# Masked cross-attention followed by a top-2 routed mixture of eight experts

A Trainium2 kernel in raw Bass, and a series of changes to it. Each change is traced through the code, then its result is given.

The attention runs over NG = 8 groups of heads: the tensor engine writes scores into `sc` and `sc1`, the scalar engine exponentiates them into `p0` and `p1`, and value products gather in `av` before they are folded through the two `turn` banks and normalised into `attn`. Two blocks of four token tiles then pass through `post` steps 0 to 3, which give the residual `x1`, the router's choice and each token's slot. The Pool engine sends rows to `slots` by indirect DMA; each expert takes its rows (the first two experts are gathered on chip), runs two layers on weights split into high and low parts, and its results are scattered into `results`. These are read back as `yk`, weighted and added to `x1` in `fin`. Five queues run side by side, ordered only by named semaphores with counted waits.

## The inputs

The reference program's inputs, by name, type and shape:

~~~text
x: float32 [2, 512, 128]
ctx_1024: float32 [2, 154, 128]
g_xattn: float32 [1]
g_ffn: float32 [1]
L0_xattn_Wq: float32 [128, 128]
L0_xattn_Wk: float32 [128, 128]
L0_xattn_Wv: float32 [128, 128]
L0_xattn_Wo: float32 [128, 128]
L0_ffn_Wr: float32 [128, 8]
L0_ffn_W1: float32 [8, 128, 512]
L0_ffn_b1: float32 [8, 512]
L0_ffn_W2: float32 [8, 512, 128]
L0_ffn_b2: float32 [8, 128]
~~~

## The kernel

This version passes the check below. Parts that the changes do not touch are left out, as marked.

~~~python
from contextlib import ExitStack
import concourse.bass as bass
from concourse import mybir
F32 = mybir.dt.float32
F32R = mybir.dt.float32r
BF16 = mybir.dt.bfloat16
F16 = mybir.dt.float16
U32 = mybir.dt.uint32
ALU = mybir.AluOpType
ACT = mybir.ActivationFunctionType
AX = mybir.AxisListType
P = 128
B, S, D = 2, 512, 128
C = 154
H, HD = 16, 8
T = B * S
NT = T // P
QT = S // P
C1 = C - P
CP = P + 32
Q1 = S - P
E, F = 8, 512
FC = F // P
TOPK = 2
CAP = max(1, int(T * 1.25 / E))
SLOTS = TOPK * CAP
ST = -(-SLOTS // P)
LAST = SLOTS - (ST - 1) * P
ROW = 132
SCALE = float(HD) ** -0.5
NEG = -1e30
EPS = 1e-5
FAR = 8192.0
NG = 4 * B
VW = 32
SPLIT_FIRST = 4
ON_CHIP = 2
PRODUCTS = ((0, 0), (0, 1), (1, 0))
def groups_of_heads(qt):
    if qt == 0:
        return [(4 * n, 4, P) for n in range(4)]
    return [(0, 3, C), (3, 3, C), (6, 3, C), (9, 3, C), (12, 2, C), (14, 2, C)]
def build(nc, x, ctxT, gx, gf, wqT, wkT, wvT, woT, wr, w1, b1T, w2, b2T, out):
    with ExitStack() as stack:
        def sb(name, shape, dt=F32):
            return stack.enter_context(nc.sbuf_tensor(name, shape, dt))
        def psum(name, shape, dt=F32):
            return stack.enter_context(nc.psum_tensor(name, shape, dt))
        def sem(name):
            return stack.enter_context(nc.semaphore(name))
        slots = nc.dram_tensor("slots", (E * SLOTS, ROW), F32, kind="Internal").ap()
        results = nc.dram_tensor("results", (TOPK * T, D), F32, kind="Internal").ap()
        X = sb("X", [P, NT, D])
        CT = sb("CT", [P, B, P + 4 * 32])
        WQ, WK, WV, WO = (sb(n, [P, D]) for n in ("WQ", "WK", "WV", "WO"))
        WR = sb("WR", [P, E])
# ... lines 57 to 60 left out
        G = sb("G", [P, 2])
# ... lines 62 to 121 left out
        WOT = wo_wr[:, 0:D]
        WRC = wo_wr[:, D:D + E]
        WOR = sb("WOR", [P, E])
# ... lines 125 to 165 left out
        y = p1[:, :, :].rearrange("p t (n d) -> p t n d", d=D)
        gelu_first = sb("gelu_first", [P, 1])
        yT = sb("yT", [P, 2, ST * P])
        result_of = sb("result_of", [P, E, ST], U32)
        yk = xn_all[:, :].rearrange("p (n k d) -> p n k d", k=TOPK, n=NT)
        fin = X
        sc = psum("sc", [P, 4, 512])
        sc1 = psum("sc1", [P, 512])
        av = psum("av", [P, 512])
        turn = [psum(f"turn{n}", [P, 512]) for n in range(2)]
        x_in = [sem(f"x_in{b}") for b in range(B)]
        ctx_in, ctx_rep, wk_in, wv_in, wq_in, wo_in, small_in = (
            sem(n) for n in ("ctx_in", "ctx_rep", "wk_in", "wv_in", "wq_in", "wo_in", "small_in"))
# ... lines 179 to 210 left out
        h_ps, h_ready, h_split = sem("h_ps"), sem("h_ready"), sem("h_split")
        yT_ps, yT_ready, y_ps, y_ready = sem("yT_ps"), sem("yT_ready"), sem("y_ps"), sem("y_ready")
        back = [sem(f"back{n}") for n in range(2)]
        padded, result_rows = sem("padded"), sem("result_rows")
        yk_in = [sem(f"yk_in{n}") for n in range(4)]
        weights_ready, second_ready = sem("weights_ready"), sem("second_ready")
        fin_ready, stored = sem("fin_ready"), sem("stored")
        x_d = x.rearrange("(n p) d -> p n d", p=P)
        out_d = out.rearrange("(n p) d -> p n d", p=P)
        res_d = results.rearrange("(n p k) d -> p n (k d)", p=P, k=TOPK)
        blocks = ((0, QT), (QT, NT))
        NPIECES = 4
        BESIDE = [(5, 0, 0), (6, 0, 2)]
        BEHIND = [(5, 0, 1), (6, 0, 3)]
        ROUTER = {2: "weights", 3: 0, 5: 1}
        maxima_todo = [(b, qt, *h) for b in range(B) for i in range(4) for qt in range(QT)
                       for h in groups_of_heads(qt) if h[0] // 4 == i]
        shares = (7, 8, 6, 6, 6, 5, 5, 1)
        maxima_first = maxima_todo[:shares[0]]
        FIRST_HEADS = 6
        def maxima_beside(g, n):
            todo = maxima_todo[sum(shares[:g + 1]):sum(shares[:g + 2])]
            cut = (0, 1, 2, 3, 4, 5, None) if g else (0, 1, 2, 4, 5, 6, None)
            return todo[cut[n]:cut[n + 1]]
# ... lines 235 to 244 left out
        def fold_use(g):
            return sum(t[0] != "pack" for t in turns[:turns.index(("fold", g)) + 1])
        block = stack.enter_context(nc.Block())
        @block.sync
        def _(sp):
            sp.dma_start(X[:, 0:QT, :], x_d[:, 0:QT, :]).then_inc(x_in[0], 16)
            sp.dma_start(CT[:, :, 0:C], ctxT[:, :, 0:C]).then_inc(ctx_in, 16)
            sp.dma_start(CT[:, :, C:CP], ctxT[:, :, 0:CP - C]).then_inc(ctx_in, 16)
            sp.dma_start(X[:, QT:NT, :], x_d[:, QT:NT, :]).then_inc(x_in[1], 16)
            sp.dma_start(WV[:, :], wvT).then_inc(wv_in, 16)
            sp.wait_ge(zero_ready, 1)
            sp.dma_start(slots.rearrange("(p n) r -> p n r", p=P),
                         slot0[:, :].unsqueeze(1).to_broadcast([P, E * SLOTS // P, ROW])).then_inc(laid, 16)
            sp.dma_start(results.rearrange("(p n) d -> p n d", p=P),
                         zeros[:, :].unsqueeze(1).to_broadcast([P, TOPK * T // P, D])).then_inc(laid, 16)
            sp.dma_start(G[:, 0:1], gx.partition_broadcast(P)).then_inc(small_in, 16)
            sp.dma_start(G[:, 1:2], gf.partition_broadcast(P)).then_inc(small_in, 16)
            sp.dma_start(WR[:, :], wr).then_inc(small_in, 16)
            sp.dma_start(B1[:, :, :], b1T).then_inc(small_in, 16)
            sp.dma_start(WO[:, :], woT).then_inc(wo_in, 16)
            sp.dma_start(B2[:, :], b2T).then_inc(wo_in, 16)
            for e in range(E):
                if 2 <= e < SPLIT_FIRST:
                    sp.wait_ge(w_split, e - 1)
                if e == SPLIT_FIRST:
                    sp.wait_ge(pv_done, NG - 1)
                if e == SPLIT_FIRST + 2:
                    sp.wait_ge(pv_done, NG)
                sp.dma_start(w1_whole(e), w1[e]).then_inc(w_in[e], 16)
                sp.dma_start(w2_whole(e), w2[e].rearrange("(c p) d -> p c d", p=P)).then_inc(w_in[e], 16)
            sp.wait_ge(sent, 16 * NT * TOPK)
            sp.wait_ge(xsT_ps, ON_CHIP)
            for e in (ON_CHIP, *range(ON_CHIP), *range(ON_CHIP + 1, E)):
                r = slice(0, ROW) if e >= ON_CHIP else slice(D, ROW)
                full = slots[e * SLOTS:e * SLOTS + (ST - 1) * P, r].rearrange("(n p) r -> p n r", p=P)
                sp.dma_start(xs[:, e, 0:ST - 1, r], full).then_inc(xs_in[e], 16)
                sp.dma_start(xs[0:LAST, e, ST - 1, r],
                             slots[e * SLOTS + (ST - 1) * P:(e + 1) * SLOTS, r]).then_inc(xs_in[e], 16)
            for n in range(2):
                sp.wait_ge(back[n], 16 * E // 2 * ST)
            n = NT // NPIECES
            for c in range(NPIECES):
                sp.dma_start(yk[:, n * c:n * c + n].rearrange("p n k d -> p n (k d)"),
                             res_d[:, n * c:n * c + n, :]).then_inc(yk_in[c], 16)
            for c in range(NPIECES):
                sp.wait_ge(fin_ready, c + 1)
                sp.dma_start(out_d[:, n * c:n * c + n, :], fin[:, n * c:n * c + n, :]).then_inc(stored, 16)
            sp.wait_ge(stored, 16 * NPIECES)
        @block.gpsimd
        def _(pool):
            steps = [0]
            def step(ins):
                steps[0] += 1
                ins.then_inc(pool_step, 1)
                pool.wait_ge(pool_step, steps[0])
# ... lines 300 to 309 left out
            pool.affine_select(out=head_mask[:, :, :], in_=head_mask[:, :, :], compare_op=ALU.is_ge,
                               fill=0.0, base=HD - 1, pattern=[[HD, 4], [32, 4]],
                               channel_multiplier=-1).then_inc(consts1, 1)
            step(pool.memset(minus_raw[:, :, :], 0.0))
            step(pool.affine_select(out=minus_raw[:, :, :], in_=minus_raw[:, :, :], compare_op=ALU.not_equal,
# ... lines 315 to 322 left out
            def root(tiles, n):
                pool.wait_ge(var_ready, n)
                nc.gpsimd.tensor_tensor(rstd[:, slice(*tiles)], mean_var[:, slice(*tiles), 1],
                                        half[:, slice(*tiles)], ALU.pow).then_inc(rstd_ready, 1)
# ... lines 327 to 357 left out
            for j in range(4):
                m = mask_k1[32 * j:32 * j + 32, :]
                step(pool.affine_select(out=m, in_=m, compare_op=ALU.is_ge, fill=NEG, base=0,
                                        pattern=[[1, 32]], channel_multiplier=-1))
            pool.memset(ones[:, :], 1.0).then_inc(consts3, 1)
            pool.wait_ge(k_packed, 4)
            for b in range(B):
                pool.tensor_tensor(k1[:, b], k_pack[:, :, b, P:CP].unsqueeze(2).to_broadcast([P, 4, 4, 32]),
                                   block_mask[:, :].unsqueeze(1).unsqueeze(3).to_broadcast([P, 4, 4, 32]),
                                   ALU.mult).then_inc(k_ready, 1)
            pool.memset(upto[:, :], 1.0).then_inc(upto_cleared, 1)
            keys_for_max(1, 0)
# ... lines 370 to 382 left out
            pool.iota(rows[:, :, D], pattern=[[TOPK * P, NT]], base=0, channel_multiplier=TOPK,
                      allow_small_or_imprecise_dtypes=True).then_inc(consts3, 1)
            def split_weights(n):
                e = n // 2
                pool.wait_ge(w_in[e], 32)
                w, part = ((w1_whole(e), w1_part[:, e]), (w2_whole(e), w2_part(e)))[n % 2]
                step(pool.tensor_copy(part[:, 0], w))
                last = pool.tensor_tensor(part[:, 1], w, part[:, 0], ALU.subtract)
                if n % 2:
                    last.then_inc(w_split, 1)
            def later_keys(g):
                pool.wait_ge(sc_free, 3 * g + 2)
                m = p0[:, g % 2, :, 0:P]
                pool.affine_select(out=m, in_=m, compare_op=ALU.is_ge, fill=0.0, base=0,
                                   pattern=[[0, 4], [1, P]], channel_multiplier=-1).then_inc(masked, 1)
            def send(k, t):
                pool.wait_ge(slot_ready, k + 1)
                pool.wait_ge(rows_ready, 1 if k == 0 else 2 + t - QT)
                for c in range(TOPK * t, TOPK * t + TOPK):
                    nc.gpsimd.indirect_dma_start(
                        out=slots, out_offset=bass.IndirectOffsetOnAxis(ap=slot_of[:, c:c + 1], axis=0),
                        in_=rows[:, t, :], in_offset=None,
                        bounds_check=E * SLOTS - 1, oob_is_err=False).then_inc(sent, 16)
            for g in range(NG):
                if g == NG - 1:
                    root(blocks[0], 3)
                    pool.wait_ge(laid, 32)
                    pool.wait_ge(consts3, 2)
                    send(0, 0)
                later_keys(g)
                if g < SPLIT_FIRST:
                    split_weights(2 * g)
                    split_weights(2 * g + 1)
            for t in range(1, QT):
                send(0, t)
            root(blocks[1], 4)
            for t in range(QT, NT):
                send(1, t)
            for e in range(E):
                pool.wait_ge(result_rows, 2 * e + 2)
                pool.wait_ge(y_ready, e + 1)
                for n in range(ST):
                    m = P if n < ST - 1 else LAST
                    nc.gpsimd.indirect_dma_start(
                        out=results, out_offset=bass.IndirectOffsetOnAxis(ap=result_of[0:m, e, n:n + 1], axis=0),
                        in_=y[0:m, e % 2, n, :], in_offset=None,
                        bounds_check=TOPK * T - 1, oob_is_err=False).then_inc(back[e % 2], 16)
        @block.scalar
        def _(act):
# ... lines 432 to 440 left out
            def turned_rows(b):
                act.wait_ge(xnT_ps, b + 1)
                act.activation(xnT[:, b, :], sc[:, b, :], ACT.Copy).then_inc(xnT_ready, 1)
            def high_queries(b):
                act.wait_ge(q_ps, b + 1)
                act.activation(qT[:, 0, b, :], (sc[:, 2, :], sc1[:, :])[b], ACT.Copy).then_inc(q_high, 1)
            turned_rows(0)
            high_queries(0)
# ... lines 449 to 466 left out
            def pack(g):
                act.wait_ge(q_packed_ps, g + 1)
                act.activation(q_pack[:, g % 4, g // 4, :], turn[turns.index(("pack", g)) % 2][:, :],
                               ACT.Copy).then_inc(q_packed, 1)
# ... lines 471 to 474 left out
            def high_weights(e):
                act.wait_ge(w_in[e], 32)
                act.activation(w1_part[:, e, 0], w1_whole(e), ACT.Copy)
                act.activation(w2_part(e)[:, 0], w2_whole(e), ACT.Copy).then_inc(w_high, 1)
            def copy_values(g):
                act.wait_ge(pv_done, g + 1)
                if g >= 2:
                    act.wait_ge(turn_full, fold_use(g - 2))
                act.activation(oT[:, g % 2, :], av[:, :], ACT.Copy).then_inc(oT_ready, 1)
            for g in range(NG):
                t = g % 2
                if g >= 2:
                    act.wait_ge(pv_done, g - 1)
                for pair in range(2):
                    heads = slice(2 * pair, 2 * pair + 2)
                    act.wait_ge(sc_full, 3 * g + pair + 1)
                    act.activation(p0[:, t, heads, :], sc[:, heads, :], ACT.Exp,
                                   scale=SCALE).then_inc(sc_free, 1)
                act.wait_ge(sc_full, 3 * g + 3)
                act.activation(p1[:, t, :], sc1[:, 0:Q1], ACT.Exp, scale=SCALE).then_inc(sc_free, 1)
                if g + 1 < NG:
                    pack(g + 1)
                if g >= 1:
                    copy_values(g - 1)
            def normalised(k):
                act.wait_ge(shift_ready, 1)
                for t in range(*blocks[k]):
                    act.activation(rows[:, t, 0:D], x1[:, t, :], ACT.Identity, bias=shift[:, t:t + 1],
                                   scale=rstd[:, t:t + 1]).then_inc(rows_ready, 1)
            def high_of_rows(k):
                tiles = slice(*blocks[k])
                act.wait_ge(rows_ready, 1 + k * QT)
                act.activation(rows_part[:, 0, tiles, :], rows[:, tiles, 0:D], ACT.Copy).then_inc(rows_high, 1)
            def exp_of_difference(k):
                tiles = slice(*blocks[k])
                act.wait_ge(diff_ready, k + 1)
                act.activation(ediff[:, tiles], diff[:, tiles], ACT.Exp).then_inc(ediff_ready, 1)
            high_of_rows(0)
            copy_values(NG - 1)
            exp_of_difference(0)
            for e in range(SPLIT_FIRST, E):
                high_weights(e)
            normalised(1)
            high_of_rows(1)
            exp_of_difference(1)
            def high_rows(e):
                act.wait_ge(xsT_ps, e + 1)
                if e >= 2:
                    act.wait_ge(h_ps, FC * (e - 1))
                act.activation(xsT[:, e % 2, 0, :], gathered(e), ACT.Copy).then_inc(xsT_high, 1)
            def add_bias(e):
# ... lines 526 to 532 left out
            def hidden(e):
                if e >= 2:
                    act.wait_ge(h_split, 2 * e - 2)
                for c in range(FC):
                    act.wait_ge(h_ps, FC * e + c + 1)
                    act.activation(hT[:, e % 2, c, :], sc[:, c, 0:SLOTS], ACT.Gelu,
                                   bias=B1[:, e, c:c + 1]).then_inc(h_ready, 1)
            for e in range(ON_CHIP):
                high_rows(e)
# ... lines 542 to 552 left out
            n = NT // NPIECES
            act.wait_ge(weights_ready, 1)
            for c in range(NPIECES):
                act.wait_ge(yk_in[c], 16)
# ... lines 557 to 560 left out
        def _(pe):
            uses, full = [0], [0]
            occupied = [None, None]
            def bank(reader=None):
                n = uses[0] % 2
                uses[0] += 1
                if occupied[n]:
                    pe.wait_ge(*occupied[n])
                if reader is None:
                    full[0] += 1
                    reader = (turn_free, full[0])
                occupied[n] = reader
                return turn[n]
# ... lines 574 to 603 left out
            def maxima(todo):
                for b, qt, h0, nh, keys in todo:
                    ps = bank()
                    use_of["maxima", 4 * b + h0 // 4] = full[0]
                    if h0 % 4 + nh > 4:
                        use_of["maxima", 4 * b + h0 // 4 + 1] = full[0]
                    o = ps[:, 0:nh * keys].rearrange("p (h k) -> p h k", h=nh)
                    mm = pe.matmul(o, qT[:, 0, b, qt * P:qt * P + P], kTr[:, b, h0:h0 + nh, 0:keys],
                                   start=True, stop=(qt >= 2), skip_group_check=True)
                    if qt == 0:
                        mm = pe.matmul(o, identb[:, :], mask_q[:, 0:nh, :], start=False, stop=True,
                                       skip_group_check=True)
                    if qt == 1:
                        mm = pe.matmul(o[:, :, P:C], identb[:, :], mask_q[:, 0:nh, 0:C1], start=False,
                                       stop=True, skip_group_check=True)
                    mm.then_inc(turn_full, 1)
# ... lines 620 to 657 left out
            def last_values(g):
                b, i = divmod(g, 4)
                pe.matmul(av[:, P:S], v1[:, b, i].rearrange("p j d -> p (j d)"), p1[:, g % 2, :],
                          start=False, stop=True, skip_group_check=True).then_inc(pv_done, 1)
            def fold_parts(g):
                pe.wait_ge(oT_ready, g + 1)
# ... lines 664 to 667 left out
                use_of["fold", g] = full[0]
            def fill(ps, n):
                for _ in range(n):
                    pe.matmul(ps, identb[:, :], mask_q[:, :, :].rearrange("p h k -> p (h k)"), start=True, stop=True,
                              skip_group_check=True)
            def post(k, n):
                tiles = range(*blocks[k])
                here = range(len(tiles))
                if n == 0:
                    pe.wait_ge(turn_free, use_of["fold", tiles[0] // QT * 4 + 3])
                    ps = bank()
                    for c, t in zip(here, tiles):
                        mm = pe.transpose(ps[:, c * P:c * P + P],
                                          attn[:, t % QT].rearrange("p i j d -> p (i j d)"), identf[:, :])
                if n == 1:
                    pe.wait_ge(turn_free, use_of[0, k])
                    pe.wait_ge(router_ready, 2 + k)
                    ps = bank()
                    for c, t in zip(here, tiles):
                        q = t % QT * P
                        mm = pe.matmul(ps[:, c * E:c * E + E], attnT[:, q:q + P], WOR[:, :],
                                       start=(c == 0), stop=True, skip_group_check=True)
                if n == 2:
                    pe.wait_ge(turn_free, use_of[0, k])
                    pe.wait_ge(wo_in, 32)
                    ps = bank()
                    for c, t in zip(here, tiles):
                        q = t % QT * P
                        mm = pe.matmul(ps[:, c * D:c * D + D], attnT[:, q:q + P], WO[:, :],
                                       start=(c == 0), stop=True, skip_group_check=True)
                if n == 3:
                    pe.wait_ge(consts3, 2)
                    ps = bank()
                    w = TOPK * E
                    behind = range(tiles[0])
                    for u in behind:
                        pe.matmul(ps[:, 0:len(tiles) * w].rearrange("p (t c) -> p t c", c=w), ones[:, :],
                                  onehot[:, u].rearrange("p k e -> p (k e)").unsqueeze(1)
                                  .to_broadcast([P, len(tiles), w]), start=(u == 0), stop=False,
                                  skip_group_check=True)
                    pe.wait_ge(onehot_ready, k + 1)
                    mm = pe.matmul(ps[:, 0:len(tiles) * w], upto[:, :],
                                   onehot[:, slice(*blocks[k])].rearrange("p t k e -> p (t k e)"),
                                   start=not behind, stop=False, skip_group_check=True)
                    for c, u in zip(here, tiles[:-1]):
                        later = len(tiles) - 1 - c
                        mm = pe.matmul(ps[:, (c + 1) * w:len(tiles) * w].rearrange("p (t c) -> p t c", c=w),
                                       ones[:, :], onehot[:, u].rearrange("p k e -> p (k e)").unsqueeze(1)
                                       .to_broadcast([P, later, w]), start=False, stop=True,
                                       skip_group_check=True)
                mm.then_inc(turn_full, 1)
                use_of[n, k] = full[0]
            def router(part):
                ps = bank()
                if part == "weights":
                    pe.wait_ge(wo_in, 32)
                    pe.wait_ge(small_in, 64)
                    pe.wait_ge(centre_ready, 1)
                    pe.transpose(ps[:, 0:D], WO[:, :], identf[:, :])
                    mm = pe.matmul(ps[:, D:D + E], centre[:, :], WR[:, :], start=True, stop=True,
                                   skip_group_check=True)
                else:
                    pe.wait_ge(router_ready, 1)
                    for t in range(QT):
                        mm = pe.matmul(ps[:, t * E:t * E + E], xnT[:, part, t * P:t * P + P], WRC, start=(t == 0),
                                       stop=True, skip_group_check=True)
                    if part == 0:
                        mm = pe.matmul(ps[:, QT * E:QT * E + E], WOT, WRC, start=False, stop=True,
                                       skip_group_check=True)
                mm.then_inc(turn_full, 1)
            def pack(g):
                b, i = divmod(g, 4)
                ps = bank((q_packed, g + 1))
                pack_dims(b, i, ps[:, :])
                pe.wait_ge(turn_free, use_of["maxima", g])
                pack_maxima(i, ps).then_inc(q_packed_ps, 1)
# ... lines 744 to 774 left out
            for g in range(NG + 2):
# ... lines 776 to 810 left out
                if g in ROUTER:
                    router(ROUTER[g])
            def gather_on_chip(e, k):
                ps = gathered(e)
                pe.wait_ge(rows_split, k + 1)
                pe.wait_ge(sel_ready, 1 if k == 0 else e + 2)
                if k == 0:
                    pe.wait_ge(sc_free, 3 * NG)
                    pe.wait_ge(oT_ready, NG)
                for t in range(*blocks[k]):
                    for part in range(2):
                        mm = pe.matmul(ps, rows_part[:, part, t, :], sel(e, t), start=(t == part == 0),
                                       stop=(t == NT - 1 and part == 1), skip_group_check=True)
                if k:
                    mm.then_inc(xsT_ps, 1)
            pe.wait_ge(sc_free, 3 * NG)
            fill(sc[:, 0, :], 3)
            post(1, 0)
            post(1, 1)
            post(1, 2)
            gather_on_chip(0, 0)
            gather_on_chip(1, 0)
            post(1, 3)
            fill(sc[:, 0, :], 16)
            def gather(e):
                ps = turn[e % 2]
                pe.wait_ge(xs_in[e], 32)
                if e < ON_CHIP + 2:
                    pe.wait_ge(turn_free, full[0])
                else:
                    pe.wait_ge(xsT_ready, e - 1)
                for n in range(ST):
                    m = P if n < ST - 1 else LAST
                    mm = pe.transpose(ps[:, n * P:n * P + m], xs[0:m, e, n, 0:D], identf[0:m, 0:m])
                mm.then_inc(xsT_ps, 1)
            def up(e):
                if e < SPLIT_FIRST:
                    pe.wait_ge(w_split, e + 1)
                else:
                    pe.wait_ge(w_late_split, e - SPLIT_FIRST + 1)
                pe.wait_ge(xsT_ready, e + 1)
                if e == 0:
                    pe.wait_ge(sc_free, 3 * NG)
                for c in range(FC):
                    if e:
                        pe.wait_ge(h_ready, FC * (e - 1) + c + 1)
                    for wp, xp in PRODUCTS:
                        mm = pe.matmul(sc[:, c, 0:SLOTS], w1_part[:, e, wp, c * P:c * P + P],
                                       xsT[:, e % 2, xp, :], start=(wp == xp == 0), stop=(wp == 1))
                    mm.then_inc(h_ps, 1)
            def down(e, chunks=range(FC)):
                ps = (sc1, av)[e % 2][:, 0:SLOTS]
                if e >= 2:
                    pe.wait_ge(y_ready, e - 1)
                for c in chunks:
                    if c % 2 == 0:
                        pe.wait_ge(h_split, 2 * e + c // 2 + 1)
                    for wp, hp in PRODUCTS:
                        mm = pe.matmul(ps, w2_part(e)[:, wp, c, :], hT_part[:, e % 2, hp, c, :],
                                       start=(c == 0 and wp == hp == 0), stop=(c == FC - 1 and wp == 1))
                if chunks[-1] == FC - 1:
                    mm.then_inc(yT_ps, 1)
            def turn_results(e):
                pe.wait_ge(yT_ready, e + 1)
                pe.wait_ge(padded, 1)
                for n in range(ST):
                    mm = pe.transpose((sc1, av)[e % 2][:, n * P:n * P + P], yT[:, e % 2, n * P:n * P + P],
                                      identf[:, :])
                mm.then_inc(y_ps, 1)
# ... lines 880 to 894 left out
                    turn_results(e - 2)
                if e > ON_CHIP:
                    down(e - 1)
            turn_results(E - 2)
            down(E - 1)
            turn_results(E - 1)
        @block.vector
        def _(dve):
            steps, uses, banks, norms = [0], [0], [0], [0]
            def step(ins):
                steps[0] += 1
                ins.then_inc(vec_step, 1)
                dve.wait_ge(vec_step, steps[0])
            def bank():
                uses[0] += 1
                dve.wait_ge(turn_full, uses[0])
                banks[0] += 1
                return turn[(banks[0] - 1) % 2]
            def pass_bank():
                banks[0] += 1
            def statistics(tiles, src):
# ... lines 916 to 921 left out
                v = mean_var[:, slice(*tiles), 1]
                dve.tensor_scalar(v, v, EPS, None, ALU.add).then_inc(var_ready, 1)
            def layernorm(tiles, src, dst, ready):
                norms[0] += 1
                dve.wait_ge(rstd_ready, norms[0])
                for t in range(*tiles):
                    last = dve.tensor_scalar(dst[:, t, 0:D], src[:, t, :], mean_var[:, t, 0:1],
                                             rstd[:, t:t + 1], ALU.subtract, ALU.mult)
                last.then_inc(ready, 1)
            def maxima(todo):
                for b, qt, h0, nh, keys in todo:
                    ps = bank()
                    dve.tensor_reduce(top[:, qt, h0:h0 + nh, 3 * HD],
                                      ps[:, 0:nh * keys].rearrange("p (h k) -> p h k", h=nh),
                                      AX.X, ALU.max).then_inc(turn_free, 1)
            def normalise(g):
                ps = bank()[:, :].rearrange("p (t j d) -> p t j d", t=QT, j=4)
                step(dve.reciprocal(inv[:, g], ps[:, :, :, HD]))
                dve.tensor_tensor(attn[:, :, g % 4], ps[:, :, :, 0:HD],
                                  inv[:, g].unsqueeze(3).to_broadcast([P, QT, 4, HD]),
                                  ALU.mult).then_inc(turn_free, 1)
            def copy_turned(dst, k):
                t0, t1 = blocks[k]
                ps = bank()
                dve.tensor_copy(dst[:, t0 % QT * P:t0 % QT * P + (t1 - t0) * P],
                                ps[:, 0:(t1 - t0) * P]).then_inc(turn_free, 1)
            def router(part):
                ps = bank()
                if part == "weights":
                    dve.tensor_copy(wo_wr[:, :], ps[:, 0:D + E]).then_inc(turn_free, 1)
                    dve.wait_ge(turn_free, uses[0])
                else:
                    tiles = slice(QT * part, QT * part + QT)
                    if part == 0:
                        dve.tensor_copy(WOR[:, :], ps[:, QT * E:QT * E + E])
                    dve.tensor_tensor(given[:, tiles, :], ps[:, 0:QT * E].rearrange("p (t e) -> p t e", e=E),
                                      std[:, tiles].unsqueeze(2).to_broadcast([P, QT, E]),
                                      ALU.mult).then_inc(turn_free, 1)
                    dve.wait_ge(turn_free, uses[0])
                dve.sem_inc(router_ready, 1)
            def add_attention(k):
                tiles = slice(*blocks[k])
                ps = bank()
                dve.scalar_tensor_tensor(x1[:, tiles, :].rearrange("p t d -> p (t d)"),
                                         ps[:, 0:(tiles.stop - tiles.start) * D], gate[:, 0:1],
                                         X[:, tiles, :].rearrange("p t d -> p (t d)"),
                                         ALU.mult, ALU.add).then_inc(turn_free, 1)
            def residual(k):
                add_attention(k)
                dve.wait_ge(turn_free, uses[0])
                statistics(blocks[k], x1)
            def row_logits(k):
# ... lines 974 to 976 left out
                dve.scalar_tensor_tensor(logits[:, t0:t1, :], ps[:, 0:(t1 - t0) * E].rearrange("p (t e) -> p t e", e=E),
                                         gate[:, 0:1], given[:, t0:t1, :], ALU.mult, ALU.add).then_inc(turn_free, 1)
                dve.wait_ge(turn_free, uses[0])
            def largest(k):
# ... lines 981 to 1033 left out
            def select_rows(k, experts):
                dve.wait_ge(slot_ready, k + 1)
                t0, t1 = blocks[k]
                part = (sel_first, sel_last)[k][:, experts]
                for t in range(t0, t1):
                    for c in range(TOPK):
                        last = dve.tensor_scalar(part[:, :, t - t0, c * CAP:c * CAP + CAP], place_no[:, experts],
                                                 float(c * CAP), slot_f[:, TOPK * t + c:TOPK * t + c + 1],
                                                 ALU.add, ALU.is_equal)
                last.then_inc(sel_ready, 1)
            def low_of_rows(k):
                tiles = slice(*blocks[k])
                dve.wait_ge(rows_high, k + 1)
                dve.tensor_tensor(rows_part[:, 1, tiles, :], rows[:, tiles, 0:D], rows_part[:, 0, tiles, :],
                                  ALU.subtract).then_inc(rows_split, 1)
            def scale_difference(k):
                tiles = slice(*blocks[k])
                dve.tensor_tensor(diff[:, tiles], diff[:, tiles], rstd[:, tiles], ALU.mult).then_inc(diff_ready, 1)
            def place(k):
                t0, t1 = blocks[k]
                cols = slice(TOPK * t0, TOPK * t1)
                ps = bank()
                dve.tensor_tensor(picked[:, cols, :],
                                  ps[:, 0:(t1 - t0) * TOPK * E].rearrange("p (c e) -> p c e", e=E),
                                  onehot[:, t0:t1].rearrange("p t k e -> p (t k) e"),
                                  ALU.mult).then_inc(turn_free, 1)
                dve.wait_ge(turn_free, uses[0])
                step(dve.tensor_reduce(rank[:, cols], picked[:, cols, :], AX.X, ALU.add))
                dve.tensor_scalar(over[:, cols], rank[:, cols], float(CAP), FAR, ALU.is_gt, ALU.mult)
                step(dve.tensor_tensor(first[:, cols], first[:, cols], rank[:, cols], ALU.add))
                dve.tensor_tensor(slot_f[:, cols], first[:, cols], over[:, cols], ALU.add)
                dve.tensor_tensor(slot_of[:, cols], first[:, cols], over[:, cols],
                                  ALU.add).then_inc(slot_ready, 1)
# ... lines 1067 to 1078 left out
            dve.tensor_tensor(kTr[:, 0, 0:FIRST_HEADS],
                              kT_part[:, 0, 0, 0:C].unsqueeze(1).to_broadcast([P, FIRST_HEADS, C]),
                              head_mask[:, :, :].rearrange("p i j -> p (i j)")[:, 0:FIRST_HEADS].unsqueeze(2)
                              .to_broadcast([P, FIRST_HEADS, C]), ALU.mult).then_inc(kTr_first, 1)
            layernorm((QT, NT), X, xn, xn_ready)
            def low_queries(b):
# ... lines 1085 to 1092 left out
            def after(k, n):
                if n == 0:
                    copy_turned(attnT, k)
                if n == 1:
                    choose(k)
                if n == 2:
                    residual(k)
                if n == 3:
                    place(k)
            for g in range(NG + 2):
# ... lines 1103 to 1108 left out
                    if when == g:
                        after(k, n)
                if g + 1 < NG:
                    pass_bank()
                for n in (3, 4, 5):
                    maxima(maxima_beside(g, n))
                for when, k, n in BEHIND:
                    if when == g:
                        after(k, n)
                if g == NG - 2:
                    layernorm(blocks[0], x1, rows, rows_ready)
                    scale_difference(0)
                if g == NG - 1:
                    select_rows(0, slice(0, ON_CHIP))
                if g == 1:
                    dve.wait_ge(rstd_ready, 2)
                    dve.tensor_tensor(std[:, :], mean_var[:, :, 1], rstd[:, :], ALU.mult)
                    dve.tensor_scalar(centre[:, :], identf[:, :], -1.0 / D, None, ALU.add).then_inc(centre_ready, 1)
                    dve.wait_ge(centre_ready, 1)
                if g in ROUTER:
                    router(ROUTER[g])
            copy_turned(attnT, 1)
            low_of_rows(0)
            choose_and_add(1)
            place(1)
            dve.wait_ge(rstd_ready, 4)
            last_tiles = slice(*blocks[1])
            dve.scalar_tensor_tensor(shift[:, last_tiles], mean_var[:, last_tiles, 0], -1.0, rstd[:, last_tiles],
                                     ALU.mult, ALU.mult).then_inc(shift_ready, 1)
            select_rows(1, slice(0, 1))
            scale_difference(1)
            low_of_rows(1)
            def mix():
                dve.wait_ge(ediff_ready, len(blocks))
                step(dve.tensor_scalar(weight[:, :, 1], ediff[:, :], 1.0, None, ALU.add))
                step(dve.reciprocal(diff[:, :], weight[:, :, 1]))
                step(dve.tensor_scalar(weight[:, :, 0], diff[:, :], gate[:, 1:2], None, ALU.mult))
                dve.tensor_tensor(weight[:, :, 1], weight[:, :, 0], ediff[:, :], ALU.mult).then_inc(weights_ready, 1)
            def low_rows(e):
                dve.wait_ge(xsT_high, e + 1)
                dve.tensor_tensor(xsT[:, e % 2, 1, :], gathered(e), xsT[:, e % 2, 0, :],
                                  ALU.subtract).then_inc(xsT_ready, 1)
            def results_out(e):
                dve.wait_ge(y_ps, e + 1)
                if e >= 2:
                    dve.wait_ge(back[e % 2], 16 * ST * (e // 2))
                dve.tensor_copy(y[:, e % 2, :, :], (sc1, av)[e % 2][:, 0:ST * D]
                                .rearrange("p (n d) -> p n d", d=D)).then_inc(y_ready, 1)
            def split_hidden(e, chunks=range(0, FC, 2)):
                t = e % 2
                if e >= 2:
                    dve.wait_ge(yT_ps, e - 1)
                for c in chunks:
                    dve.wait_ge(h_ready, FC * e + c + 2)
                    h = hT[:, t, c:c + 2, :]
                    step(dve.tensor_copy(hT_part[:, t, 0, c:c + 2, 0:SLOTS], h))
                    dve.tensor_tensor(hT_part[:, t, 1, c:c + 2, 0:SLOTS], h, hT_part[:, t, 0, c:c + 2, 0:SLOTS],
                                      ALU.subtract).then_inc(h_split, 1)
            dve.memset(yT[:, :, SLOTS:ST * P], 0.0).then_inc(padded, 1)
            def low_weights(e):
                dve.wait_ge(w_high, e - SPLIT_FIRST + 1)
                dve.tensor_tensor(w1_part[:, e, 1], w1_whole(e), w1_part[:, e, 0], ALU.subtract)
                dve.tensor_tensor(w2_part(e)[:, 1], w2_whole(e), w2_part(e)[:, 0],
                                  ALU.subtract).then_inc(w_late_split, 1)
            def rows_of_results(e):
                dve.wait_ge(xs_in[e], 32)
                dve.tensor_tensor(result_of[:, e, 0:ST - 1], xs[:, e, 0:ST - 1, D], choice_row[:, 0:ST - 1],
                                  ALU.add).then_inc(result_rows, 1)
                dve.tensor_tensor(result_of[0:LAST, e, ST - 1:ST], xs[0:LAST, e, ST - 1, D:D + 1],
                                  choice_row[0:LAST, ST - 1:ST], ALU.add).then_inc(result_rows, 1)
            low_rows(0)
            select_rows(1, slice(1, 2))
            split_hidden(0, (0,))
            low_rows(1)
            split_hidden(0, (2,))
            split_hidden(1)
            mix()
            results_out(0)
            low_weights(SPLIT_FIRST)
            results_out(1)
            low_rows(ON_CHIP)
            for e in range(ON_CHIP):
                rows_of_results(e)
            low_weights(SPLIT_FIRST + 1)
            for e in range(ON_CHIP, E):
                if e + 1 < E:
                    low_rows(e + 1)
                if e >= ON_CHIP + 2:
                    results_out(e - 2)
                split_hidden(e)
                rows_of_results(e)
                if e < SPLIT_FIRST:
                    low_weights(e + SPLIT_FIRST - ON_CHIP + 2)
            results_out(E - 2)
            results_out(E - 1)
            n = NT // NPIECES
            for c in range(NPIECES):
                tiles = slice(n * c, n * c + n)
                dve.wait_ge(yk_in[c], 16)
                for t in range(n * c, n * c + n):
                    last = dve.scalar_tensor_tensor(fin[:, t, :], yk[:, t, 0, :], weight[:, t, 0:1],
                                                    x1[:, t, :], ALU.mult, ALU.add)
                step(last)
                dve.wait_ge(second_ready, c + 1)
                dve.tensor_tensor(fin[:, tiles, :], fin[:, tiles, :], yk[:, tiles, 1, :],
                                  ALU.add).then_inc(fin_ready, 1)
def kernel(x, ctx_1024, g_xattn, g_ffn, L0_xattn_Wq, L0_xattn_Wk, L0_xattn_Wv, L0_xattn_Wo,
           L0_ffn_Wr, L0_ffn_W1, L0_ffn_b1, L0_ffn_W2, L0_ffn_b2):
# ... lines 1217 to 1237 left out
    for name, a in arrays.items():
        arrays[name] = a = np.ascontiguousarray(a)
        args.append(nc.dram_tensor(name, a.shape, mybir.dt.from_np(a.dtype), kind="ExternalInput").ap())
    out = nc.dram_tensor("out", (T, D), F32, kind="ExternalOutput").ap()
# ... lines 1242 to 1245 left out
~~~

## The check

Each version is built for the chip and then run in the instruction-level simulator with its race detector on. The run must end, and the outputs must be finite and agree with the reference within bounds. A version can fail by a data race (a PSUM bank conflict among them), a semaphore race, a deadlock, NaN or inf, wrong values, a read of memory that it has not written, or a refusal by the build. The simulator fills memory that was never written with NaN and refuses most reads of bytes that still belong to an earlier tile.

## Change 1, to the kernel above

This one passes the check and is taken as given; a later change starts from it.

~~~diff
--- before.py
+++ after.py
@@ -169,6 +169,11 @@
         result_of = sb("result_of", [P, E, ST], U32)
         yk = xn_all[:, :].rearrange("p (n k d) -> p n k d", k=TOPK, n=NT)
         fin = X
+        tok_no = W1[:, :, :].rearrange("p e f -> p (e f)")
+        hot = p0_all[:, 0:ST * T].rearrange("p (n t) -> p n t", n=ST)
+        tok_of = sb("tok_of", [P, ST])
+        last_pick = sb("last_pick", [P, NT, TOPK])
+        last_weight = sb("last_weight", [P, NT])
         sc = psum("sc", [P, 4, 512])
         sc1 = psum("sc1", [P, 512])
         av = psum("av", [P, 512])
@@ -214,6 +219,7 @@
         padded, result_rows = sem("padded"), sem("result_rows")
         yk_in = [sem(f"yk_in{n}") for n in range(4)]
         weights_ready, second_ready = sem("weights_ready"), sem("second_ready")
+        tok_ready, hot_ready, last_ps = sem("tok_ready"), sem("hot_ready"), sem("last_ps")
         fin_ready, stored = sem("fin_ready"), sem("stored")
         x_d = x.rearrange("(n p) d -> p n d", p=P)
         out_d = out.rearrange("(n p) d -> p n d", p=P)
@@ -281,7 +287,7 @@
                 sp.dma_start(xs[0:LAST, e, ST - 1, r],
                              slots[e * SLOTS + (ST - 1) * P:(e + 1) * SLOTS, r]).then_inc(xs_in[e], 16)
             for n in range(2):
-                sp.wait_ge(back[n], 16 * E // 2 * ST)
+                sp.wait_ge(back[n], 16 * ST * len(range(n, E - 1, 2)))
             n = NT // NPIECES
             for c in range(NPIECES):
                 sp.dma_start(yk[:, n * c:n * c + n].rearrange("p n k d -> p n (k d)"),
@@ -413,12 +419,15 @@
                 if g < SPLIT_FIRST:
                     split_weights(2 * g)
                     split_weights(2 * g + 1)
+                if g == SPLIT_FIRST:
+                    pool.iota(tok_no, pattern=[[1, T]], base=0, channel_multiplier=0,
+                              allow_small_or_imprecise_dtypes=True).then_inc(tok_ready, 1)
             for t in range(1, QT):
                 send(0, t)
             root(blocks[1], 4)
             for t in range(QT, NT):
                 send(1, t)
-            for e in range(E):
+            for e in range(E - 1):
                 pool.wait_ge(result_rows, 2 * e + 2)
                 pool.wait_ge(y_ready, e + 1)
                 for n in range(ST):
@@ -898,6 +907,17 @@
             turn_results(E - 2)
             down(E - 1)
             turn_results(E - 1)
+            pe.wait_ge(hot_ready, ST)
+            pe.wait_ge(y_ready, E)
+            pe.wait_ge(h_ready, FC * E)
+            for t in range(NT):
+                for n in range(ST):
+                    m = P if n < ST - 1 else LAST
+                    mm = pe.matmul(sc[:, t // 2, t % 2 * P:t % 2 * P + P], hot[0:m, n, t * P:t * P + P],
+                                   y[0:m, (E - 1) % 2, n, :], start=(t % 2 == n == 0), stop=(n == ST - 1),
+                                   skip_group_check=True)
+                if t % 2:
+                    mm.then_inc(last_ps, 1)
         @block.vector
         def _(dve):
             steps, uses, banks, norms = [0], [0], [0], [0]
@@ -1176,6 +1196,27 @@
                                   ALU.add).then_inc(result_rows, 1)
                 dve.tensor_tensor(result_of[0:LAST, e, ST - 1:ST], xs[0:LAST, e, ST - 1, D:D + 1],
                                   choice_row[0:LAST, ST - 1:ST], ALU.add).then_inc(result_rows, 1)
+            def tokens_of_last(n):
+                m = P if n < ST - 1 else LAST
+                if n == 0:
+                    dve.wait_ge(tok_ready, 1)
+                    dve.wait_ge(xs_in[E - 1], 32)
+                    dve.tensor_scalar(tok_of[:, 0:ST - 1], xs[:, E - 1, 0:ST - 1, D], 1.0 / TOPK, None, ALU.mult)
+                    step(dve.tensor_scalar(tok_of[0:LAST, ST - 1:ST], xs[0:LAST, E - 1, ST - 1, D:D + 1], 1.0 / TOPK,
+                                           None, ALU.mult))
+                dve.tensor_scalar(hot[0:m, n, :], tok_no[0:m], tok_of[0:m, n:n + 1], None,
+                                  ALU.is_equal).then_inc(hot_ready, 1)
+            def mix_of_last():
+                dve.wait_ge(weights_ready, 1)
+                step(dve.tensor_tensor(last_pick[:, :, :], onehot[:, :, :, E - 1], weight[:, :, :], ALU.mult))
+                dve.tensor_reduce(last_weight[:, :], last_pick[:, :, :], AX.X, ALU.add)
+            def add_last(c):
+                n = NT // NPIECES
+                dve.wait_ge(last_ps, c + 1)
+                for t in range(n * c, n * c + n):
+                    last = dve.scalar_tensor_tensor(x1[:, t, :], sc[:, t // 2, t % 2 * P:t % 2 * P + P],
+                                                    last_weight[:, t:t + 1], x1[:, t, :], ALU.mult, ALU.add)
+                return last
             low_rows(0)
             select_rows(1, slice(1, 2))
             split_hidden(0, (0,))
@@ -1183,6 +1224,7 @@
             split_hidden(0, (2,))
             split_hidden(1)
             mix()
+            mix_of_last()
             results_out(0)
             low_weights(SPLIT_FIRST)
             results_out(1)
@@ -1196,11 +1238,17 @@
                 if e >= ON_CHIP + 2:
                     results_out(e - 2)
                 split_hidden(e)
-                rows_of_results(e)
+                if e < E - 1:
+                    rows_of_results(e)
+                if SPLIT_FIRST <= e < SPLIT_FIRST + ST:
+                    tokens_of_last(e - SPLIT_FIRST)
                 if e < SPLIT_FIRST:
                     low_weights(e + SPLIT_FIRST - ON_CHIP + 2)
             results_out(E - 2)
             results_out(E - 1)
+            for c in range(NPIECES):
+                last = add_last(c)
+            step(last)
             n = NT // NPIECES
             for c in range(NPIECES):
                 tiles = slice(n * c, n * c + n)
~~~

## Change 2, to the kernel above

This one passes the check and is taken as given; a later change starts from it.

~~~diff
--- before.py
+++ after.py
@@ -220,9 +220,9 @@
         res_d = results.rearrange("(n p k) d -> p n (k d)", p=P, k=TOPK)
         blocks = ((0, QT), (QT, NT))
         NPIECES = 4
-        BESIDE = [(5, 0, 0), (6, 0, 2)]
-        BEHIND = [(5, 0, 1), (6, 0, 3)]
-        ROUTER = {2: "weights", 3: 0, 5: 1}
+        BESIDE = [(6, 0, 1), (7, 0, 3)]
+        BEHIND = [(5, 0, 0), (6, 0, 2)]
+        ROUTER = {2: "weights", 4: "rows"}
         maxima_todo = [(b, qt, *h) for b in range(B) for i in range(4) for qt in range(QT)
                        for h in groups_of_heads(qt) if h[0] // 4 == i]
         shares = (7, 8, 6, 6, 6, 5, 5, 1)
@@ -395,29 +395,28 @@
                 m = p0[:, g % 2, :, 0:P]
                 pool.affine_select(out=m, in_=m, compare_op=ALU.is_ge, fill=0.0, base=0,
                                    pattern=[[0, 4], [1, P]], channel_multiplier=-1).then_inc(masked, 1)
-            def send(k, t):
-                pool.wait_ge(slot_ready, k + 1)
-                pool.wait_ge(rows_ready, 1 if k == 0 else 2 + t - QT)
-                for c in range(TOPK * t, TOPK * t + TOPK):
-                    nc.gpsimd.indirect_dma_start(
-                        out=slots, out_offset=bass.IndirectOffsetOnAxis(ap=slot_of[:, c:c + 1], axis=0),
-                        in_=rows[:, t, :], in_offset=None,
-                        bounds_check=E * SLOTS - 1, oob_is_err=False).then_inc(sent, 16)
             for g in range(NG):
-                if g == NG - 1:
+                if g == 7:
                     root(blocks[0], 3)
-                    pool.wait_ge(laid, 32)
-                    pool.wait_ge(consts3, 2)
-                    send(0, 0)
                 later_keys(g)
                 if g < SPLIT_FIRST:
                     split_weights(2 * g)
                     split_weights(2 * g + 1)
-            for t in range(1, QT):
-                send(0, t)
+            pool.wait_ge(laid, 32)
+            pool.wait_ge(consts3, 2)
+            def send(k):
+                t0, t1 = blocks[k]
+                pool.wait_ge(slot_ready, k + 1)
+                for c in range(TOPK * t0, TOPK * t1):
+                    if c % TOPK == 0:
+                        pool.wait_ge(rows_ready, 1 if k == 0 else 2 + c // TOPK - t0)
+                    nc.gpsimd.indirect_dma_start(
+                        out=slots, out_offset=bass.IndirectOffsetOnAxis(ap=slot_of[:, c:c + 1], axis=0),
+                        in_=rows[:, c // TOPK, :], in_offset=None,
+                        bounds_check=E * SLOTS - 1, oob_is_err=False).then_inc(sent, 16)
+            send(0)
             root(blocks[1], 4)
-            for t in range(QT, NT):
-                send(1, t)
+            send(1)
             for e in range(E):
                 pool.wait_ge(result_rows, 2 * e + 2)
                 pool.wait_ge(y_ready, e + 1)
@@ -681,7 +680,7 @@
                                           attn[:, t % QT].rearrange("p i j d -> p (i j d)"), identf[:, :])
                 if n == 1:
                     pe.wait_ge(turn_free, use_of[0, k])
-                    pe.wait_ge(router_ready, 2 + k)
+                    pe.wait_ge(router_ready, 2)
                     ps = bank()
                     for c, t in zip(here, tiles):
                         q = t % QT * P
@@ -726,14 +725,12 @@
                     pe.transpose(ps[:, 0:D], WO[:, :], identf[:, :])
                     mm = pe.matmul(ps[:, D:D + E], centre[:, :], WR[:, :], start=True, stop=True,
                                    skip_group_check=True)
-                else:
+                if part == "rows":
                     pe.wait_ge(router_ready, 1)
-                    for t in range(QT):
-                        mm = pe.matmul(ps[:, t * E:t * E + E], xnT[:, part, t * P:t * P + P], WRC, start=(t == 0),
-                                       stop=True, skip_group_check=True)
-                    if part == 0:
-                        mm = pe.matmul(ps[:, QT * E:QT * E + E], WOT, WRC, start=False, stop=True,
-                                       skip_group_check=True)
+                    pe.matmul(ps[:, 0:E], WOT, WRC, start=True, stop=True, skip_group_check=True)
+                    for t in range(NT):
+                        mm = pe.matmul(ps[:, E + t * E:2 * E + t * E], xnT[:, t // QT, t % QT * P:t % QT * P + P],
+                                       WRC, start=False, stop=True, skip_group_check=True)
                 mm.then_inc(turn_full, 1)
             def pack(g):
                 b, i = divmod(g, 4)
@@ -826,12 +823,12 @@
             pe.wait_ge(sc_free, 3 * NG)
             fill(sc[:, 0, :], 3)
             post(1, 0)
+            gather_on_chip(0, 0)
             post(1, 1)
             post(1, 2)
-            gather_on_chip(0, 0)
             gather_on_chip(1, 0)
             post(1, 3)
-            fill(sc[:, 0, :], 16)
+            fill(sc[:, 0, :], 8)
             def gather(e):
                 ps = turn[e % 2]
                 pe.wait_ge(xs_in[e], 32)
@@ -950,12 +947,10 @@
                 if part == "weights":
                     dve.tensor_copy(wo_wr[:, :], ps[:, 0:D + E]).then_inc(turn_free, 1)
                     dve.wait_ge(turn_free, uses[0])
-                else:
-                    tiles = slice(QT * part, QT * part + QT)
-                    if part == 0:
-                        dve.tensor_copy(WOR[:, :], ps[:, QT * E:QT * E + E])
-                    dve.tensor_tensor(given[:, tiles, :], ps[:, 0:QT * E].rearrange("p (t e) -> p t e", e=E),
-                                      std[:, tiles].unsqueeze(2).to_broadcast([P, QT, E]),
+                if part == "rows":
+                    dve.tensor_copy(WOR[:, :], ps[:, 0:E])
+                    dve.tensor_tensor(given[:, :, :], ps[:, E:E + NT * E].rearrange("p (t e) -> p t e", e=E),
+                                      std[:, :].unsqueeze(2).to_broadcast([P, NT, E]),
                                       ALU.mult).then_inc(turn_free, 1)
                     dve.wait_ge(turn_free, uses[0])
                 dve.sem_inc(router_ready, 1)
@@ -1185,10 +1180,8 @@
             mix()
             results_out(0)
             low_weights(SPLIT_FIRST)
+            low_rows(ON_CHIP)
             results_out(1)
-            low_rows(ON_CHIP)
-            for e in range(ON_CHIP):
-                rows_of_results(e)
             low_weights(SPLIT_FIRST + 1)
             for e in range(ON_CHIP, E):
                 if e + 1 < E:
@@ -1196,7 +1189,8 @@
                 if e >= ON_CHIP + 2:
                     results_out(e - 2)
                 split_hidden(e)
-                rows_of_results(e)
+                for n in range(e + 1) if e == ON_CHIP else (e,):
+                    rows_of_results(n)
                 if e < SPLIT_FIRST:
                     low_weights(e + SPLIT_FIRST - ON_CHIP + 2)
             results_out(E - 2)
~~~

## Change 3, on top of change 1

~~~diff
--- before.py
+++ after.py
@@ -1214,7 +1214,7 @@
                 n = NT // NPIECES
                 dve.wait_ge(last_ps, c + 1)
                 for t in range(n * c, n * c + n):
-                    last = dve.scalar_tensor_tensor(x1[:, t, :], sc[:, t // 2, t % 2 * P:t % 2 * P + P],
+                    last = dve.scalar_tensor_tensor(x1[:, t, :], sc[:, t // QT, t % QT * P:t % QT * P + P],
                                                     last_weight[:, t:t + 1], x1[:, t, :], ALU.mult, ALU.add)
                 return last
             low_rows(0)
~~~

The change makes `add_last` read tile `t` from `sc` at bank `t // QT` and column block `t % QT`. Two things are to be checked: whether that location is where the matmuls with `hot` and `y` leave tile `t`, and whether the wait on `last_ps` for piece `c` covers every `sc` bank which that piece reads.

The matmuls leave tile t in `sc[:, t // 2, t % 2 * P:t % 2 * P + P]`: two tiles per bank, in columns 0:256 of banks 0 to 3. With QT = 4, `add_last` reads tiles 0 to 3 from the four column blocks of bank 0 and tiles 4 to 7 from bank 1. Only tiles 0 and 1 agree. Tile 4 is taken from bank 1, columns 0:128, where tile 2 lies.

Tiles 2 and 3 are taken from bank 0, columns 256:512, which no product with `hot` writes. The Trainium skill's page "PSUM — Partial Sum Buffer" says a starting matmul clears bits, not data, so old bytes remain: expert 7's output of `up` in 256:320, since SLOTS = 320, and beyond it the mask values of `fill(sc[:, 0, :], 16)`. `last_weight` scales these into `x1`.

Piece c waits for `last_ps` at c + 1, when banks 0 to c are complete. Pieces 0 and 1 read bank 0, and pieces 2 and 3 read bank 1, never a bank above c. The reads are ordered; what they fetch from tile 2 onward is wrong, and `fin` carries it to the output.

Verdict: it gives wrong values.

Result: the version gave wrong values.

~~~text
output 0 (2, 512, 128): relative error 7.097e+28 (under 2e-2 is asked for); farthest at (0, 506, 123): 7.886607411971701e+29 for 0.1142137199640274
~~~

## Change 4, to the kernel above

~~~diff
--- before.py
+++ after.py
@@ -481,6 +481,11 @@
                 if g >= 2:
                     act.wait_ge(turn_full, fold_use(g - 2))
                 act.activation(oT[:, g % 2, :], av[:, :], ACT.Copy).then_inc(oT_ready, 1)
+            def exp_of_difference(k):
+                tiles = slice(*blocks[k])
+                act.wait_ge(diff_ready, k + 1)
+                act.wait_ge(consts3, 2)
+                act.activation(rows[:, tiles, D + 1], diff[:, tiles], ACT.Exp).then_inc(ediff_ready, 1)
             for g in range(NG):
                 t = g % 2
                 if g >= 2:
@@ -496,6 +501,8 @@
                     pack(g + 1)
                 if g >= 1:
                     copy_values(g - 1)
+                if g == NG - 1:
+                    exp_of_difference(0)
             def normalised(k):
                 act.wait_ge(shift_ready, 1)
                 for t in range(*blocks[k]):
@@ -505,18 +512,13 @@
                 tiles = slice(*blocks[k])
                 act.wait_ge(rows_ready, 1 + k * QT)
                 act.activation(rows_part[:, 0, tiles, :], rows[:, tiles, 0:D], ACT.Copy).then_inc(rows_high, 1)
-            def exp_of_difference(k):
-                tiles = slice(*blocks[k])
-                act.wait_ge(diff_ready, k + 1)
-                act.activation(ediff[:, tiles], diff[:, tiles], ACT.Exp).then_inc(ediff_ready, 1)
             high_of_rows(0)
             copy_values(NG - 1)
-            exp_of_difference(0)
             for e in range(SPLIT_FIRST, E):
                 high_weights(e)
+            exp_of_difference(1)
             normalised(1)
             high_of_rows(1)
-            exp_of_difference(1)
             def high_rows(e):
                 act.wait_ge(xsT_ps, e + 1)
                 if e >= 2:
~~~

The change has `exp_of_difference` write column `D + 1` of `rows` in place of `ediff`, and calls it earlier for both blocks. Two things are to be checked: whether `mix` finds the exponentials of both blocks in the `ediff` it reads, and whether each write of that `rows` column is ordered against the `indirect_dma_start` in `send` that reads the whole row.

`mix` waits for `ediff_ready` at 2 and then reads `ediff[:, :]`. Both calls still give their increment, so the wait passes. The activation that the diff removes was the one printed writer of `ediff`; its replacement writes `rows[:, tiles, D + 1]`. Unless a left-out line makes `ediff` a view of that column, neither block's exponential is in it, which is a second fault. It is met later, because `mix` follows `split_hidden(1)` in the expert phase, while the first write of the `rows` column belongs to scalar trip g = 7.

For block 1, `exp_of_difference(1)` stands ahead of `normalised(1)` on the scalar queue, and `send(1, t)` waits for that function's `rows_ready` increments, so this write comes first. For block 0, `rows_ready` reaches 1 from the vector `layernorm`. In Pool trip 7, `send(0, 0)` waits for that and `slot_ready`, then starts two DMAs with `in_=rows[:, t, :]`, all 132 columns, 129 included. The scalar write covers column 129 of tiles 0 to 3 and waits only for `diff_ready` 1 and `consts3` 2. The DMAs report on `sent`, which it never awaits, and `send` never awaits `ediff_ready`. Read and write of `rows` race.

Verdict: it fails with a data race.

Result: the version failed with a data race.

~~~text
RaceCondition: Single-core race (core 0)
WRITE(rows) without proper synchronization with prior op READ(rows) that updates sent to 32, but this WRITE only waited on sent >= 0. The prior op is SDMA packets on SWDGE queue 0 (qPoolDynamic) engines 0,1,2,3,4,5,6,7,8,9,10,11,12,13,14,15 (#1 on engine 0).
Prior Instruction I-288 :  PL DMACopy out=[dt.float32@slots_set:[[132, 2560], [1, 132]]] in=[dt.float32@rows_set:[[1056, 128], [1, 132]], dt.uint32@slot_of_set+1:[[16, 128], [1, 1]], R[Pool_val_2559_286]] queue=qPoolDynamic mode=Copy oob_is_err=False cce_op=AluOpType.bypass single_packet=False ant_dge_precooked=False  update:S[sent]+=16
[cut]
~~~

## Change 5, on top of change 2

~~~diff
--- before.py
+++ after.py
@@ -1107,14 +1107,15 @@
                     pass_bank()
                 for n in (3, 4, 5):
                     maxima(maxima_beside(g, n))
+                if g == NG - 1:
+                    layernorm(blocks[0], x1, rows, rows_ready)
+                    scale_difference(0)
+                    select_rows(0, slice(0, ON_CHIP))
+                if g == NG:
+                    low_of_rows(0)
                 for when, k, n in BEHIND:
                     if when == g:
                         after(k, n)
-                if g == NG - 2:
-                    layernorm(blocks[0], x1, rows, rows_ready)
-                    scale_difference(0)
-                if g == NG - 1:
-                    select_rows(0, slice(0, ON_CHIP))
                 if g == 1:
                     dve.wait_ge(rstd_ready, 2)
                     dve.tensor_tensor(std[:, :], mean_var[:, :, 1], rstd[:, :], ALU.mult)
@@ -1123,7 +1124,6 @@
                 if g in ROUTER:
                     router(ROUTER[g])
             copy_turned(attnT, 1)
-            low_of_rows(0)
             choose_and_add(1)
             place(1)
             dve.wait_ge(rstd_ready, 4)
~~~

The change moves the first block's `layernorm` and `scale_difference` one iteration later, before `select_rows`, and `low_of_rows(0)` into iteration `NG` of the vector loop. Two things are to be checked: whether the `rows_high` wait in `low_of_rows(0)` can be met without vector work placed after it, and whether the later `rows_ready` and `diff_ready` increments still reach their waiters without a circular wait.

`low_of_rows(0)` in trip 8 waits for `rows_high` at 1, raised by `high_of_rows(0)` right behind the scalar loop. That needs `rows_ready` at 1, given in vector trip 7, and the end of the scalar loop, whose last step is `copy_values(6)`. The `turn_free` increments of folds 6 and 7 and of `copy_turned(attnT, 1)` can be awaited by the tensor engine only once fold 6 is issued. `fold_parts(6)` waits for `oT_ready` at 7, which `copy_values(6)` raises, so the scalar loop is over by then.

`layernorm` in trip 7 waits for `rstd_ready` at 3, from `root(blocks[0], 3)`, which waits for `var_ready` at 3 from `residual(0)` in trip 6. The waiters on the moved increments are `high_of_rows(0)`, `send(0)` behind the Pool loop, and `exp_of_difference(0)`. The first holds back `copy_values(7)` and hence fold 7; behind the other two stand only block 1's rows and the expert phase. `attn` has four slots, `g % 4`, and `post(0, 0)` reads block 0's four in trip 5; groups 4 to 7 are normalised in trips 6 to 9 of `range(NG + 2)`. Fold 7 is thus needed only behind the `layernorm`, and no circle closes.

Verdict: it passes the check.

Result: the version passed the check.
